# A change to a kernel

A Trainium2 kernel in raw Bass for eight cores. Each change is traced through the code before it is run; then its result is given, and at the end why.

## The inputs

From the reference program:

~~~python
kernel_name = 'mk_sandwich_d1_jaxref_r8_811da1'
~~~

The reference program's inputs, by name, type and shape, before any split over the cores:

~~~text
L0_attn_x: float32 [4, 1024, 128]
L0_attn_w_attn: float32 [384, 128]
L0_attn_b_attn: float32 [384]
L0_attn_w_proj: float32 [128, 128]
L0_attn_b_proj: float32 [128]
L0_attn_w_assign: float32 [64, 128]
L0_ffn_ln1_g: float32 [128]
L0_ffn_ln1_b: float32 [128]
L0_ffn_w_qkv: float32 [128, 384]
L0_ffn_b_qkv: float32 [384]
L0_ffn_w_o: float32 [128, 128]
L0_ffn_b_o: float32 [128]
L0_ffn_ln2_g: float32 [128]
L0_ffn_ln2_b: float32 [128]
L0_ffn_gate_w: float32 [128, 8]
L0_ffn_gate_b: float32 [8]
L0_ffn_W1: float32 [8, 128, 512]
L0_ffn_b1: float32 [8, 512]
L0_ffn_W2: float32 [8, 512, 128]
L0_ffn_b2: float32 [8, 128]
~~~

## The kernel

This version passes the check below. Parts that the changes do not touch are left out, as marked.

~~~python
import struct
from typing import Callable
from dataclasses import dataclass
import concourse.bass as bass
from concourse import mybir
from contextlib import ExitStack
P = 128
B, T, C = 4, 1024, 128
CORES = 8
OWN = B * T // CORES
H, D = 16, 8
HG, J = 4, 4
# ... lines 13 to 20 left out
PARTS = 3
PAIRS = [(1, 3), (1, 2), (1, 1), (2, 1), (3, 1), (2, 2)]
ROWS = len(PAIRS) * D
KROWS = ROWS + PARTS
MASKS = 64
# ... lines 26 to 28 left out
TABS = 8 + GS + 2 * KSPAN + NCL + NOCT
# ... lines 30 to 44 left out
class Chain:
    def __init__(self, eng, sem):
        self.eng, self.sem, self.n = eng, sem, 0
    def __call__(self, ins):
        self.n += 1
        ins.then_inc(self.sem, 1)
        self.eng.wait_ge(self.sem, self.n)
class Buffers:
    pass
def program(nc, A, out):
    ctx = ExitStack()
    v = Buffers()
    with ctx:
        def sb(name, shape, dt=fp32):
            return ctx.enter_context(nc.sbuf_tensor(name, shape, dt))
        v.sem = lambda name: ctx.enter_context(nc.semaphore(name))
        dram = lambda name, shape: nc.dram_tensor(name, shape, bf16, kind="Internal").ap()
        v.q1_dram, v.k1_dram = (dram(f"{n}_parts1", [2, PARTS, D, H, 512]) for n in "qk")
        v.c1_dram = dram("c_parts1", [PARTS, D, H, NCL])
        v.q2_dram, v.k2_dram = (dram(f"{n}_parts2", [H * D, len(PAIRS), w]) for n, w in (("q", OWN), ("k", T)))
        v.ps = ctx.enter_context(nc.psum_tensor("ps", [P, 8, 512], fp32))
        v.ident, v.identb = sb("ident", [P, P]), sb("identb", [P, P], bf16)
# ... lines 67 to 69 left out
        v.hT = sb("hT", [P, T])
        v.Qst = sb("Qst", [P, 2, HG, J, 512], bf16)
        v.Kst = sb("Kst", [P, HG, J, TK], bf16)
        v.K2 = v.Qst[:, 0, :, :, :].rearrange("p g j n -> p g (j n)").rearrange("p g (j n) -> p g j n", j=2)
        v.Q2 = sb("Q2", [P, HG, 2 * OWN], bf16)
        v.Vst = sb("Vst", [P, NT, H, HW])
        v.Vcl = sb("Vcl", [P, H // 2, 2 * HW])
        work = sb("work", [P, 2 * (T + TK) + PARTS * (T + TK) // 2])
# ... lines 78 to 81 left out
        v.QF, v.QR, v.KF, v.KR = (carve(w) for w in (T, T, TK, TK))
        v.Qp = carve(PARTS * T // 2).bitcast(bf16).rearrange("p (a n) -> p a n", a=PARTS)
        v.Kp = carve(PARTS * TK // 2).bitcast(bf16).rearrange("p (a n) -> p a n", a=PARTS)
        place[0] = 0
        v.ring = [carve(512) for _ in range(8)]
        v.Osb = [carve(512) for _ in range(2)]
        v.rec = carve(4 * J)
        v.hid = v.ring
        v.w1, v.w2 = sb("w1", [P, 3 * C]), sb("w2", [P, 3 * C])
        v.wp, v.wo = sb("wp", [P, C]), sb("wo", [P, C])
        v.bprow, v.borow = sb("bprow", [P, C]), sb("borow", [P, C])
        v.W1, v.W2 = sb("W1", [P, E, DFF]), sb("W2", [P, E, FC, C])
        v.b1T = sb("b1T", [P, E, FC])
        v.b2b = sb("b2b", [P, E, C])
        v.gw, v.gbrow, v.iota = sb("gw", [P, E]), sb("gbrow", [P, E]), sb("iota", [P, E])
        tabs = sb("tabs", [P, TABS])
        place[0] = 0
        def table(n):
            place[0] += n
            return tabs[:, place[0] - n:place[0]]
        v.tabs = tabs
        v.cols, v.qtab, v.ktab, v.ctab, v.ind = (table(n) for n in (8, GS, 2 * KSPAN, NCL, NOCT))
        (v.BQ1, v.BK1, v.BQ2, v.BK2, v.G1, v.B1, v.G2, v.B2) = range(8)
        v.bvrow = sb("bvrow", [P, 2, C])
        v.eps = sb("eps", [P, 1])
        v.stat, v.mv = sb("stat", [P, NT, 6]), sb("mv", [P, NT, 2])
# ... lines 108 to 113 stand in the diff
        v.Mpart = [sb(f"Mpart{i}", [P, PARTS * J * 4], bf16) for i in range(2)]
        v.MT = [sb(f"MT{i}", [PARTS * J * 4, P], bf16) for i in range(2)]
        v.was = sb("was", [P, NT, C])
        v.Y = v.was
        v.GL, v.red = sb("GL", [P, 6, NOWN, E]), sb("red", [P, 7, NOWN])
        v.EW = sb("EW", [P, NOWN, E])
        v.late = v.sem("late_loaded")
        v.experts_in = v.sem("experts_loaded")
        v.mask_loaded, v.maxima_set = v.sem("masks_loaded"), v.sem("maxima_rows_loaded")
        v.masked0, v.masked = v.sem("first_masks_copied"), v.sem("masks_copied")
        v.q_stored, v.k_stored = ([v.sem(f"{n}_parts_half{h}_stored") for h in range(2)] for n in "qk")
        v.c_stored, v.c_loaded = v.sem("cluster_parts_stored"), v.sem("cluster_parts_loaded")
# ... lines 126 to 132 stand in the diff
            @block.sync
            def _(sp):
                for stage in stages:
                    stage.sync(sp)
            @block.scalar
            def _(act):
# ... lines 139 to 141 left out
            def _(pool):
# ... lines 143 to 145 left out
            def _(dve):
# ... lines 147 to 149 left out
            def _(pe):
# ... lines 151 to 161 left out
def row_stats(dve, chain, v, src, n):
    for t in range(n):
        last = dve.bn_stats(v.stat[:, t, :], src(t))
    chain(last)
    for t in range(n):
        last = dve.bn_aggr(v.mv[:, t, :], v.stat[:, t, :])
# ... lines 168 to 185 stand in the diff
        rows = A["x"].rearrange("(t p) c -> p t c", p=P)
        for n in range(2):
            sp.dma_start(v.X[:, n * 4:n * 4 + 4, :], rows[:, n * 4:n * 4 + 4, :]).then_inc(S[f"x{n}"], 16)
        sp.dma_start(v.ident[:, :], A["c_ident"]).then_inc(S["ident"], 16)
        sp.dma_start(v.w1[:, :], A["w_qkv1"]).then_inc(S["w1"], 16)
        sp.dma_start(v.was[:, :, :], A["w_assign"].rearrange("(t p) c -> p t c", p=P)).then_inc(S["was"], 16)
        sp.dma_start(v.tabs[:, :], A["c_tabs"]).then_inc(S["tabs"], 16)
        sp.dma_start(v.Qst[0:MASKS, 0, 0, 0, :], qm[:, cols(0)]).then_inc(v.mask_loaded, 16)
        sp.dma_start(v.Kst[0:MASKS, 0, 0, :], km).then_inc(v.mask_loaded, 16)
        sp.dma_start(v.Qst[0:MASKS, 1, 0, 0, :], qm[:, cols(1)]).then_inc(v.mask_loaded, 16)
        sp.dma_start(v.Qst[MAX0:MAX1].rearrange("p h g j n -> p (h g j n)"), A["c_zeros"].bitcast(bf16))          .then_inc(v.maxima_set, 16)
        sp.dma_start(v.Kst[MAX0:MAX1].rearrange("p g j n -> p (g j n)"), A["c_ones"].bitcast(bf16)).then_inc(v.maxima_set, 16)
        sp.dma_start(v.bvrow[:, 0, :], A["b_v1"].partition_broadcast(P)).then_inc(S["bv"], 16)
        store(sp, 0)
    def store(eng, n):
        for a in range(PARTS):
            eng.wait_ge(ready["q", a], n + 1)
            eng.dma_start(v.q1_dram[n, a].rearrange("d h n -> h d n"), v.Qp[:, a, cols(n)]).then_inc(v.q_stored[n], 16)
            eng.wait_ge(ready["k", a], n + 1)
            eng.dma_start(v.k1_dram[n, a].rearrange("d h n -> h d n"), v.Kp[:, a, cols(n)]).then_inc(v.k_stored[n], 16)
    def copy_query_masks(act, g):
        first = 0 if g else 1
        act.activation(v.Qst[0:MASKS, 0, g, first:J], over(v.Qst[0:MASKS, 0, 0, 0, :], J - first), ACT.Copy)
    def copy_key_masks(act, g):
        first = 0 if g else 1
        act.activation(v.Kst[0:MASKS, g, first:J].bitcast(fp32), over(v.Kst[0:MASKS, 0, 0, :].bitcast(fp32), J - first),
                       ACT.Copy).then_inc(v.masked0, 1)
    def scalar(act):
        for n in range(2):
            act.wait_ge(S["aggr"], n + 1)
            act.activation(v.small[:, 0, n * 4:n * 4 + 4], v.mv[:, n * 4:n * 4 + 4, 1], ACT.Sqrt,
                           bias=v.eps[:, 0:1]).then_inc(S["root"], 1)
            if n:
                act.activation(v.small[:, 7, 0:1], v.eps[:, 0:1], ACT.Exp)
            act.wait_ge(S["turned"], n + 1)
            act.activation(v.hT[:, cols(n)], v.ps[:, n, :], ACT.Copy).then_inc(S["hT"], 1)
        act.wait_ge(v.mask_loaded, 48)
        copy_query_masks(act, 0)
        for n in range(2):
            act.wait_ge(S["qf"], n + 1)
            act.activation(v.Qp[:, 0, cols(n)], v.QF[:, cols(n)], ACT.Copy).then_inc(ready["q", 0], 1)
            act.wait_ge(S["kf"], n + 1)
            act.activation(v.Kp[:, 0, cols(n)], v.KF[:, cols(n)], ACT.Copy).then_inc(ready["k", 0], 1)
            if n == 0:
                act.wait_ge(S["shifted"], 1)
                act.activation(v.wT[:, :], v.sm[:, :], ACT.Exp).then_inc(S["ex"], 1)
                copy_key_masks(act, 0)
            else:
                act.wait_ge(S["cx_ps"], 1)
                act.activation(v.cxT[:, :].rearrange("p (a c) -> p a c", a=2), over(v.ps[:, 1, 0:NCL], 2), ACT.Copy)\
                   .then_inc(S["cx"], 1)
            act.wait_ge(S["qr"], n + 1)
            act.activation(v.Qp[:, 1, cols(n)], v.QR[:, cols(n)], ACT.Copy).then_inc(ready["q", 1], 1)
            act.wait_ge(S["kr"], n + 1)
            act.activation(v.Kp[:, 1, cols(n)], v.KR[:, cols(n)], ACT.Copy).then_inc(ready["k", 1], 1)
        for a in range(PARTS):
            act.wait_ge(v.kc_ready, a + 1)
            act.dma_start(v.c1_dram[a].rearrange("d h n -> h d n"), v.Kp[:, a, T:TK]).then_inc(v.c_stored, 16)
# ... lines 244 to 249 stand in the diff
        chain(pool.memset(v.Vcl[:, :, :], 0.0))
        chain(pool.memset(v.Vst[:, :, :, D:D + 1], 1.0))
        chain(pool.memset(v.Vcl[0:64, :, D:D + 1], 1.0))
# ... lines 253 to 272 stand in the diff
            dve.wait_ge(S[f"x{n}"], 16)
            for t in half:
                last = dve.bn_stats(v.stat[:, t, :], v.X[:, t, :])
            chain(last)
            for t in half:
                last = dve.bn_aggr(v.mv[:, t, :], v.stat[:, t, :])
            last.then_inc(S["aggr"], 1)
            dve.wait_ge(S["root"], n + 1)
            chain(dve.reciprocal(v.small[:, 1, n * 4:n * 4 + 4], v.small[:, 0, n * 4:n * 4 + 4]))
            for t in half:
                dve.tensor_scalar(v.XN[:, t, :], v.X[:, t, :], v.mv[:, t, 0:1], v.small[:, 1, t:t + 1],
                                  ALU.subtract, ALU.mult).then_inc(S["norm"], 1)
        dve.wait_ge(S["was"], 16)
        dve.wait_ge(S["norm"], NT)
        chain(dve.tensor_tensor(v.was[:, :, :], v.was[:, :, :], v.XN[:, :, :], ALU.mult))
        dve.tensor_reduce(v.lg[:, :], v.was[:, :, :], AX.X, ALU.add).then_inc(S["lg"], 1)
        def value_q(n):
            dve.wait_ge(S["q_ps"], n + 1)
            dve.scalar_tensor_tensor(grouped(v.QF[:, cols(n)]), grouped(v.ps[:, 2 + n, :]), v.cols[:, v.BQ1:v.BQ1 + 1],
                                     over(v.qtab, NG // 2), ALU.add, ALU.mult).then_inc(S["qf"], 1)
        def value_k(n):
            dve.wait_ge(S["k_ps"], n + 1)
            dve.scalar_tensor_tensor(grouped(v.KF[:, cols(n)]), grouped(v.ps[:, 4 + n, :]), v.cols[:, v.BK1:v.BK1 + 1],
                                     sliding(v.ktab, n * KSPAN, NG // 2, NCPG, GS), ALU.add, ALU.mult).then_inc(S["kf"], 1)
        def rest_q(n):
            dve.wait_ge(ready["q", 0], n + 1)
            dve.wait_ge(S["qf"], n + 1)
            dve.tensor_tensor(v.QR[:, cols(n)], v.QF[:, cols(n)], v.Qp[:, 0, cols(n)], ALU.subtract).then_inc(S["qr"], 1)
        def rest_k(n):
            dve.wait_ge(ready["k", 0], n + 1)
            dve.wait_ge(S["kf"], n + 1)
            dve.tensor_tensor(v.KR[:, cols(n)], v.KF[:, cols(n)], v.Kp[:, 0, cols(n)], ALU.subtract).then_inc(S["kr"], 1)
        def last_q(n):
            dve.wait_ge(ready["q", 1], n + 1)
            dve.wait_ge(S["qr"], n + 1)
            dve.tensor_tensor(v.Qp[:, 2, cols(n)], v.QR[:, cols(n)], v.Qp[:, 1, cols(n)], ALU.subtract)\
               .then_inc(ready["q", 2], 1)
        def last_k(n):
            dve.wait_ge(ready["k", 1], n + 1)
            dve.wait_ge(S["kr"], n + 1)
            dve.tensor_tensor(v.Kp[:, 2, cols(n)], v.KR[:, cols(n)], v.Kp[:, 1, cols(n)], ALU.subtract)\
               .then_inc(ready["k", 2], 1)
        dve.wait_ge(S["tabs"], 16)
# ... lines 316 to 321 left out
        dve.tensor_tensor(sm, lgT, over(v.sm2[:, 0, :], NTPC, 2), ALU.subtract).then_inc(S["shifted"], 1)
# ... lines 323 to 339 left out
        chain(dve.scalar_tensor_tensor(KC, v.ps[:, 4, 0:NCL], v.cols[:, v.BK1:v.BK1 + 1], v.ctab, ALU.add, ALU.mult))
        kc = lambda part: v.Kp[:, part, T:TK]
        dve.tensor_copy(kc(0), KC).then_inc(v.kc_ready, 1)
        dve.wait_ge(v.kc_ready, 1)
        chain(dve.tensor_tensor(v.KR[:, T:TK], KC, kc(0), ALU.subtract))
        dve.tensor_copy(kc(1), v.KR[:, T:TK]).then_inc(v.kc_ready, 1)
        dve.wait_ge(v.kc_ready, 2)
        dve.tensor_tensor(kc(2), v.KR[:, T:TK], kc(1), ALU.subtract).then_inc(v.kc_ready, 1)
        last_q(1)
        last_k(1)
        dve.wait_ge(S["ident"], 16)
        dve.tensor_copy(v.identb[:, :], v.ident[:, :])
        dve.wait_ge(S["bv"], 16)
        dve.wait_ge(S["v_ps"], 1)
        dve.wait_ge(S["const"], 5)
        dve.tensor_tensor(v.Vst[:, :, :, 0:D], bank(v, 6).rearrange("p (t h d) -> p t h d", t=NT, h=H),
                          over(v.bvrow[:, 0, :].rearrange("p (h d) -> p h d", h=H), NT), ALU.add)
        for i in range(2):
            rows = slice(64 * i, 64 * i + 64)
            pairs = lambda ap: ap.rearrange("p (k i d) -> p k i d", i=2, d=D)[:, :, i, :]
            last = dve.tensor_tensor(v.Vcl[rows, :, HW * i:HW * i + D], pairs(v.ps[rows, 4, P:2 * P]),
# ... lines 361 to 366 stand in the diff
                pe.wait_ge(S["norm"], t + 1)
                last = pe.transpose(v.ps[:, n, t % 4 * C:t % 4 * C + C], v.XN[:, t, :], v.ident[:, :])
            last.then_inc(S["turned"], 1)
            if n:
                pe.wait_ge(S["lg"], 1)
                pe.transpose(v.ps[0:NT, 0, 0:P], v.lg[:, :], v.ident[:, :]).then_inc(S["lgT"], 1)
            pe.wait_ge(S["w1"], 16)
            pe.wait_ge(S["hT"], n + 1)
            pe.matmul(v.ps[:, 2 + n, :], v.w1[:, 0:C], v.hT[:, cols(n)], start=True, stop=True).then_inc(S["q_ps"], 1)
            pe.matmul(v.ps[:, 4 + n, :], v.w1[:, C:2 * C], v.hT[:, cols(n)], start=True, stop=True).then_inc(S["k_ps"], 1)
        for t in range(NT):
            last = pe.matmul(v.ps[:, 6 + t // 4, t % 4 * C:t % 4 * C + C], v.hT[:, t * P:t * P + P],
                             v.w1[:, 2 * C:3 * C], start=True, stop=True)
        last.then_inc(S["v_ps"], 1)
        pe.wait_ge(S["wT"], 1)
        pe.transpose(v.ps[:, 0, 2 * P:2 * P + NT], v.sm[:, :], v.ident[0:NT, 0:NT]).then_inc(S["wback"], 1)
        pe.wait_ge(S["aw"], 1)
        for t in range(NT):
            at = t * NOCT
            last = pe.matmul(v.ps[:, 1, at:at + NOCT], v.XN[:, t, :], v.Aw[:, at:at + NOCT], start=True, stop=True)
        last.then_inc(S["cx_ps"], 1)
        pe.wait_ge(S["kf"], 1)
# ... lines 389 to 394 stand in the diff
def stacked_rows(row, n):
    return slice(MASKS + row * D, MASKS + (row + n) * D)
def load_queries(eng, v, h, gs, sem):
    for row, a, n in Q_STACK:
        src = v.q1_dram[h, a:a + n, :, gs.start * J:gs.stop * J, :].rearrange("a d j n -> (a d) (j n)")
        eng.dma_start(v.Qst[stacked_rows(row, n), h, gs].rearrange("p g j n -> p (g j n)"), src).then_inc(sem, 16)
def load_keys(eng, v, h, gs, sem):
    for row, a, n in K_STACK:
        src = v.k1_dram[h, a:a + n, :, gs.start * J:gs.stop * J, :].rearrange("a d j n -> (a d) j n")
        eng.dma_start(v.Kst[stacked_rows(row, n), gs, :, h * 512:h * 512 + 512].rearrange("p g j n -> p (g j) n"),
                      src).then_inc(sem, 16)
def load_clusters(eng, v):
    for row, a, n in K_STACK:
        eng.dma_start(v.Kst[stacked_rows(row, n), :, :, T:TK].rearrange("p g j n -> p (g j) n"),
                      v.c1_dram[a:a + n].rearrange("a d h n -> (a d) h n")).then_inc(v.c_loaded, 16)
def store_part(eng, dram, side, a, src):
    at = [i for i, pair in enumerate(PAIRS) if pair[side] == a + 1]
    step = at[1] - at[0] if len(at) > 1 else 1
# ... lines 413 to 424 stand in the diff
            (v.bprow[:, :], A["b_proj"].partition_broadcast(P)), (v.borow[:, :], A["b_o"].partition_broadcast(P)),
            (v.gw[:, :], A["gate_w"]),
            (v.gbrow[:, :], A["gate_b"].partition_broadcast(P)), (v.iota[:, :], A["c_iota"]),
            (v.b1T[:, :, :], A["b1T"]), (v.b2b[:, :, :].rearrange("p e c -> p (e c)"), A["b2"].partition_broadcast(P))]
def expert_loads(A, v):
    return [(v.W1[:, :, :], A["W1"].rearrange("e p f -> p e f")),
            (v.W2[:, :, :, :].rearrange("p e f c -> p (e f) c"), A["W2"].rearrange("e (f p) c -> p (e f) c", p=P))]
def attend1(A, v):
    S = {n: v.sem(f"a1_{n}") for n in (
        "s1_full", "s1_free", "chain", "split", "turn", "mt", "rows0", "rows1", "s2_full", "exp", "av", "osb",
        "over", "normed")}
    UNITS = 2 * HG
    QU = T // 2
    TILES = QU // P
    M = J * TILES
# ... lines 440 to 448 left out
    place = lambda u: (u % HG, u // HG)
    def order():
        steps, waiting, due = [], [], []
        pieces = 0
        def look_ahead(want, c=0):
            nonlocal pieces
            while pieces < min(want, UNITS * PIECES):
# ... lines 456 to 461 left out
                if pieces == UNITS * PIECES:
                    due.append((c + LAST_TURN_AFTER, "turn", UNITS - 1, 0))
# ... lines 464 to 471 left out
        for c in range(UNITS * CHUNKS):
# ... lines 473 to 480 left out
                    steps.append(event[1:])
        values(len(waiting))
        steps.extend(event[1:] for event in sorted(due))
        return steps
    STEPS = order()
# ... lines 486 to 491 stand in the diff
        sp.wait_ge(v.k_stored[0], 16 * PARTS)
        load_keys(sp, v, 0, slice(0, 1), v.k_loaded[0])
        load_queries(sp, v, 0, slice(1, HG), v.q_loaded[1])
        sp.wait_ge(v.c_stored, 16 * PARTS)
        load_clusters(sp, v)
        load_keys(sp, v, 0, slice(1, HG), v.k_loaded[1])
        for u in range(UNITS):
            g, h = place(u)
# ... lines 500 to 511 stand in the diff
        for s in range(SLOTS):
            sp.wait_ge(S[f"rows{s}"], 16 * (UNITS // SLOTS))
    def spare_bank(pe, turned, overs):
        for sem, n in (("mt", turned), ("normed", overs)):
            if n:
                pe.wait_ge(S[sem], n)
    def tensor(pe):
        n1 = n2 = turned = overs = 0
        for kind, u, k in STEPS:
            g, h = place(u)
            Q, K = v.Qst[0:MAX1, h, g], v.Kst[0:MAX1, g]
            if kind == "piece":
                if k == 0:
                    pe.wait_ge(v.q_loaded[2 if h else min(g, 1)], 16 * len(Q_STACK))
# ... lines 526 to 535 stand in the diff
                q0, k0 = k * P, h * 512 + k * P
                for j in range(J):
                    at = j % 2 * (P + NCL)
                    pe.matmul(banks[:, j // 2, at:at + P], Q[:, j, q0:q0 + P], K[:, j, k0:k0 + P],
                              start=True, stop=True)
                    last = pe.matmul(banks[:, j // 2, at + P:at + P + NCL], Q[:, j, q0:q0 + P],
                                     K[:, j, T:TK], start=True, stop=True)
                last.then_inc(S["s1_full"], 1)
                n1 += 1
            elif kind == "turn":
                pe.wait_ge(S["split"], u + 1)
                spare_bank(pe, turned, overs)
                pe.transpose(v.ps[0:PARTS * M, 7, 0:P // 2].bitcast(bf16), v.Mpart[u % SLOTS][:, 0:PARTS * M],
                             v.identb[:, :])\
                  .then_inc(S["turn"], 1)
                turned += 1
            elif kind == "chunk":
                if k == 0:
                    pe.wait_ge(S[f"rows{u % SLOTS}"], 16 * (u // SLOTS + 1))
# ... lines 555 to 557 left out
                if k < 2:
                    for i in range(2):
                        last = pe.matmul(o[64 * i:64 * i + 64, :], K[:, 2 * k + i, T:TK],
                                         Q[:, 2 * k + i, :], start=True, stop=True)
                else:
                    q0, k0 = (k - 2) * P, h * 512 + (k - 2) * P
                    for j in range(J):
                        last = pe.matmul(o[:, j * P:j * P + P], K[:, j, k0:k0 + P], Q[:, j, q0:q0 + P],
# ... lines 566 to 591 left out
    def vector(dve):
        chain = Chain(dve, S["chain"])
        n1 = 0
        for kind, u, k in STEPS:
            s = u % SLOTS
            if kind == "piece":
# ... lines 598 to 605 left out
                if k == PIECES - 1:
# ... lines 607 to 612 left out
                    dve.tensor_tensor(part[2], r, part[1], ALU.subtract).then_inc(S["split"], 1)
            elif kind == "turn":
                if u >= SLOTS:
                    dve.wait_ge(S[f"rows{s}"], 16 * (u // SLOTS))
                dve.wait_ge(S["turn"], u + 1)
                dve.tensor_copy(v.MT[s][0:PARTS * M, :], v.ps[0:PARTS * M, 7, 0:P // 2].bitcast(bf16))\
                   .then_inc(S["mt"], 1)
            elif kind == "over":
                g, h = place(u)
                dve.wait_ge(S["over"], u + 1)
                heads = v.ps[:, 7, 0:QU].rearrange("p (t j r) -> p t j r", t=TILES, j=J)
                chain(dve.reciprocal(v.rec[:, 0:M], v.ps[:, 7, 0:QU].rearrange("p (n r) -> p n r", r=HW)[:, :, D]))
                att = v.XN[:, h * TILES:h * TILES + TILES, g * J * D:(g + 1) * J * D]
                dve.tensor_tensor(att.rearrange("p t (j d) -> p t j d", j=J), heads[:, :, :, 0:D],
                                  over(v.rec[:, 0:M].rearrange("p (t j) -> p t j", j=J), D, 3), ALU.mult)\
                   .then_inc(S["normed"], 1)
    def scalar(act):
        n = 0
        for kind, u, k in STEPS:
# ... lines 632 to 638 left out
            elif kind == "copy":
# ... lines 640 to 642 left out
                act.activation(v.Osb[u % 2][:, 0:QU], v.ps[:, 6, 0:QU], ACT.Copy).then_inc(S["osb"], 1)
    return Stage(sync, scalar, nothing, vector, tensor)
def attend2(A, v):
    S = {n: v.sem(f"a2_{n}") for n in (
        "slot_full", "slot_free", "chain", "chain_pool", "joined", "split", "rows0", "rows1", "s2_full", "exp", "av", "osb")}
    cuts = [(128, 128, 128, 128)] + [(256, 256)] * (HG - 2) + [(256, 128, 128)]
    spans = [(g, sum(cuts[g][:i]), cuts[g][i]) for g in range(HG) for i in range(len(cuts[g]))]
# ... lines 650 to 657 stand in the diff
    TURN_AFTER, OVER_AFTER = 3, 1
    LAG, GROUP = 2, 2
    RING, BANKS = len(v.ring), 3
    SLOTS = 2
    def order():
        steps, waiting, due = [], [], []
        pieces = [(u, k) for u in range(UNITS) for k in range(pieces_of(u))]
        fills = [(u, k) for u in range(UNITS) for k in range(steps_of(u))]
        done = 0
        start = [sum(steps_of(w) for w in range(u)) for u in range(UNITS)]
        want = [max(sum(pieces_of(w) for w in range(u + 1)) for u in range(UNITS) if max(0, start[u] - LEAD) <= c)
# ... lines 669 to 684 left out
        for c, (u, k) in enumerate(fills):
# ... lines 686 to 690 left out
            steps.append(("fill", u, k))
# ... lines 692 to 706 left out
        steps.extend(("over", w, 0) for at, w in overs)
        return steps
    STEPS = order()
    slots = [(kind, u) for kind, u, k in STEPS if kind in ("piece", "turn", "over")]
    turned, normed = ([slots.index((kind, u)) + 1 for u in range(UNITS)] for kind in ("turn", "over"))
# ... lines 712 to 737 stand in the diff
                sp.dma_start(*heavy[u - 1]).then_inc(v.experts_in, 16)
        for s in range(SLOTS):
            sp.wait_ge(S[f"rows{s}"], sent[s])
    slot = lambda n: v.ps[:, n % 2 * 2:n % 2 * 2 + 2, :]
    rows_in = lambda u: 32 * (u // SLOTS + 1)
    def tensor(pe):
# ... lines 744 to 748 left out
        for kind, u, k in STEPS:
            g, q0, nq = spans[u]
            Q, K = stack(u), v.K2[:, g]
            if kind == "piece":
                if k == 0:
                    pe.wait_ge(v.stacked2[g], loads_of(g))
                banks = free_slot()
                t, jp, half = k // 4, k // 2 % 2, k % 2
                for i in range(2):
                    rows = slice(64 * i, 64 * i + KROWS)
                    last = pe.matmul(banks[:, i, :], Q[rows, jp, t * P:t * P + P],
                                     K[rows, jp, half * 512:half * 512 + 512], start=True, stop=True)
                last.then_inc(S["slot_full"], 1)
                n1 += 1
            elif kind == "turn":
                R = PARTS * 4 * tiles(u)
                pe.wait_ge(S["split"], u + 1)
# ... lines 766 to 769 left out
            elif kind == "fill":
                if k == 0:
                    pe.wait_ge(S[f"rows{u % SLOTS}"], rows_in(u))
# ... lines 773 to 775 left out
                for a in range(keys(u)):
                    for i in range(2):
                        rows = slice(64 * i, 64 * i + KROWS)
# ... lines 779 to 802 left out
    def vector(dve):
        chain = Chain(dve, S["chain"])
        n1 = 0
        for kind, u, k in STEPS:
            s = u % SLOTS
            g, q0, nq = spans[u]
# ... lines 809 to 812 left out
            if kind == "piece":
                t, jp, half = k // 4, k // 2 % 2, k % 2
# ... lines 815 to 819 left out
                if k == pieces_of(u) - 1:
                    M = 4 * tiles(u)
                    dve.wait_ge(S["slot_free"], n1)
                    if u >= SLOTS:
                        dve.wait_ge(S["split"], u - SLOTS + 1)
                    dve.tensor_tensor(v.Mneg[s][:, 0:M], v.Mhalf[s][:, 0, 0:M], v.Mhalf[s][:, 1, 0:M], ALU.min)\
                       .then_inc(S["joined"], 1)
            elif kind == "turn":
                R = PARTS * 4 * tiles(u)
                if u >= SLOTS:
                    dve.wait_ge(S[f"rows{s}"], rows_in(u - SLOTS))
# ... lines 831 to 845 left out
    def gpsimd(pool):
        chain = Chain(pool, S["chain_pool"])
        for u in range(UNITS):
            s, M = u % SLOTS, 4 * tiles(u)
            m, r = (x[s][:, 0:M].rearrange("p (i n) -> p i n", i=2) for x in (v.Mneg, v.Mres))
            by_part = v.Mpart[s][:, 0:PARTS * M].rearrange("p (i a n) -> p i a n", i=2, a=PARTS)
            part = [by_part[:, :, a, :] for a in range(PARTS)]
            pool.wait_ge(S["joined"], u + 1)
            if u >= SLOTS:
                pool.wait_ge(S["slot_free"], turned[u - SLOTS])
            chain(pool.tensor_copy(part[0], m))
            chain(pool.tensor_tensor(r, m, part[0], ALU.subtract))
            chain(pool.tensor_copy(part[1], r))
            pool.tensor_tensor(part[2], r, part[1], ALU.subtract).then_inc(S["split"], 1)
    def scalar(act):
        n = groups = 0
        for kind, u, k in STEPS:
            if kind == "fill":
# ... lines 864 to 872 left out
            elif kind == "copy":
                nq = spans[u][2]
# ... lines 875 to 877 left out
                act.activation(v.Osb[u % 2][:, 0:nq], v.ps[:, 7, 0:nq], ACT.Copy).then_inc(S["osb"], 1)
    return Stage(sync, scalar, gpsimd, vector, tensor)
def project(pe, v, t, w):
    return pe.matmul(v.ps[:, t, 0:C], v.hT[:, t * P:t * P + P], w[:, :], start=True, stop=True)
def prepare2(v):
    S = {n: v.sem(f"p2_{n}") for n in (
# ... lines 884 to 894 stand in the diff
        for n in range(2):
            for t in range(n * 4, n * 4 + 4):
                last = pe.transpose(v.ps[:, 6 + n, t % 4 * C:t % 4 * C + C], v.XN[:, t, :], v.ident[:, :])
            last.then_inc(S["att_turned"], 1)
        for t in range(NT):
# ... lines 900 to 902 left out
            project(pe, v, t, v.wp).then_inc(S["y_ps"], 1)
        for n in range(2):
            for t in range(n * 4, n * 4 + 4):
                pe.wait_ge(S["norm_s" if n else "norm"], t % 4 + 1)
                last = pe.transpose(v.ps[:, 2 + n, t % 4 * C:t % 4 * C + C], v.XN[:, t, :], v.ident[:, :])
# ... lines 908 to 922 stand in the diff
        for n, src in ((1, v.mv[:, :, 1]), (2, v.mv[:, :, 1]), (3, vz)):
            act.wait_ge(S["aggr"], n)
            act.activation(std, src, ACT.Sqrt, bias=v.eps[:, 0:1]).then_inc(S["root"], 1)
        act.wait_ge(S["aggr"], 4)
        for t in range(4, NT):
            act.activation(v.XN[:, t, :], v.X[:, t, :], ACT.Identity, bias=shift[:, t:t + 1], scale=rr[:, t:t + 1])\
               .then_inc(S["norm_s"], 1)
        act.wait_ge(S["turned"], 1)
        act.activation(v.hT[:, 0:512], v.ps[:, 2, :], ACT.Identity, bias=col(v.B1), scale=col(v.G1))\
# ... lines 932 to 950 stand in the diff
    def vector(dve):
        chain = Chain(dve, S["chain"])
        dve.wait_ge(S["att_turned"], 2)
        dve.tensor_copy(v.hT[:, 512:T], v.ps[:, 7, :]).then_inc(S["att1"], 1)
        for t in range(NT):
# ... lines 956 to 958 left out
            dve.tensor_tensor(v.Y[:, t, :], v.ps[:, t, 0:C], v.bprow[:, :], ALU.add).then_inc(S["y"], 1)
# ... lines 960 to 966 left out
        last.then_inc(S["aggr"], 1)
        dve.wait_ge(S["root"], 1)
        chain(dve.reciprocal(rstd, std))
        dve.tensor_tensor(v.shift1[:, :], v.mv[:, :, 0], rstd, ALU.mult)
        for t in range(NT):
            last = dve.scalar_tensor_tensor(v.X[:, t, :], v.Y[:, t, :], rstd[:, t:t + 1], v.X[:, t, :],
                                            ALU.mult, ALU.add)
        chain(last)
        row_stats(dve, chain, v, lambda t: v.X[:, t, :], NT).then_inc(S["aggr"], 1)
        dve.wait_ge(S["root"], 2)
        chain(dve.reciprocal(rz, std))
        chain(dve.tensor_tensor(vz, v.mv[:, :, 1], rz, ALU.mult))
        dve.tensor_tensor(vz, vz, rz, ALU.mult).then_inc(S["aggr"], 1)
        dve.wait_ge(S["root"], 3)
        chain(dve.reciprocal(r2, std))
        chain(dve.tensor_tensor(rr, rz, r2, ALU.mult))
        dve.scalar_tensor_tensor(shift, v.mv[:, :, 0], -1.0, rr, ALU.mult, ALU.mult).then_inc(S["aggr"], 1)
        for t in range(4):
            dve.tensor_scalar(v.XN[:, t, :], v.X[:, t, :], v.mv[:, t, 0:1], rr[:, t:t + 1],
                              ALU.subtract, ALU.mult).then_inc(S["norm"], 1)
        for t in range(NOWN):
            dve.tensor_scalar(v.Z[:, t, :], v.X[:, t, :], v.mv[:, t, 0:1], rz[:, t:t + 1], ALU.subtract, ALU.mult)\
               .then_inc(S["z"], 1)
        dve.wait_ge(S["turned"], 2)
        dve.tensor_scalar(v.hT[:, 512:T], v.ps[:, 3, :], col(v.G1), col(v.B1), ALU.mult, ALU.add)\
# ... lines 992 to 1012 stand in the diff
        "att_turned", "att", "y_ps", "chain", "aggr", "root", "norm", "turned", "hT", "added")}
    std, rstd = v.small[:, 0, 0:NOWN], v.small[:, 1, 0:NOWN]
    col = lambda k: v.cols[:, k:k + 1]
    v.routed = S["hT"]
    def tensor(pe):
        pe.wait_ge(v.attended2, v.n_attended2)
        for t in range(NOWN):
            last = pe.transpose(v.ps[:, 4, t * C:t * C + C], v.XN[:, t, :], v.ident[:, :])
# ... lines 1021 to 1024 left out
        for t in range(NOWN):
            pe.wait_ge(S["norm"], t + 1)
            last = pe.transpose(v.ps[:, 5, t * C:t * C + C], v.XN[:, t, :], v.ident[:, :])
        last.then_inc(S["turned"], 1)
    def scalar(act):
        act.wait_ge(S["att_turned"], 1)
        act.activation(v.hT[:, 0:OWN], v.ps[:, 4, :], ACT.Copy).then_inc(S["att"], 1)
        act.wait_ge(S["aggr"], 1)
        act.activation(std, v.mv[:, 0:NOWN, 1], ACT.Sqrt, bias=v.eps[:, 0:1]).then_inc(S["root"], 1)
        act.wait_ge(S["turned"], 1)
        act.activation(v.hT[:, 0:OWN], v.ps[:, 5, :], ACT.Identity, bias=col(v.B2), scale=col(v.G2))\
           .then_inc(S["hT"], 1)
    def vector(dve):
        chain = Chain(dve, S["chain"])
        for t in range(NOWN):
            dve.wait_ge(S["y_ps"], t + 1)
            dve.tensor_tensor(v.Z[:, t, :], v.Z[:, t, :], v.ps[:, t, 0:C], ALU.add).then_inc(S["added"], 1)
# ... lines 1042 to 1048 left out
        last.then_inc(S["aggr"], 1)
        dve.wait_ge(S["root"], 1)
        chain(dve.reciprocal(rstd, std))
        for t in range(NOWN):
            dve.tensor_scalar(v.XN[:, t, :], v.Z[:, t, :], v.mv[:, t, 0:1], rstd[:, t:t + 1],
                              ALU.subtract, ALU.mult).then_inc(S["norm"], 1)
    return Stage(nothing, scalar, nothing, vector, tensor)
def experts(v, out):
    S = {n: v.sem(f"e_{n}") for n in (
# ... lines 1058 to 1093 left out
    def scalar(act):
# ... lines 1095 to 1104 left out
        for t in range(NOWN):
            act.wait_ge(S["aggr"], t + 1)
            act.activation(std[:, t:t + 1], v.mv[:, t, 1:2], ACT.Sqrt, bias=v.eps[:, 0:1]).then_inc(S["root"], 1)
    def vector(dve):
        chain = Chain(dve, S["chain"])
        def finish(t):
            dve.wait_ge(S["root"], t + 1)
# ... lines 1112 to 1114 left out
            dve.scalar_tensor_tensor(v.Z[:, t, :], v.X[:, t, :], v.shift1[:, t:t + 1], v.Z[:, t, :],
                                     ALU.subtract, ALU.add).then_inc(S["fin"], 1)
# ... lines 1117 to 1129 left out
        dve.tensor_tensor(delta, m2, m1, ALU.subtract).then_inc(S["delta"], 1)
# ... lines 1131 to 1146 left out
        for e in range(E):
            if e + 1 < E:
                add_b2(e + 1)
            for t in range(NOWN):
# ... lines 1151 to 1156 left out
                if e == E - 1:
# ... lines 1158 to 1160 left out
                    dve.bn_aggr(v.mv[:, t, :], v.stat[:, t, :]).then_inc(S["aggr"], 1)
# ... lines 1162 to 1167 left out
    def sync(sp):
        for t in range(NOWN):
            sp.wait_ge(S["fin"], t + 1)
            sp.dma_start(out[t * P:t * P + P, :], v.Z[:, t, :]).then_inc(S["stored"], 16)
        sp.wait_ge(S["stored"], 16 * NOWN)
# ... lines 1173 to 1203 left out
def kernel(**inputs):
# ... lines 1205 to 1220 left out
    for core in range(CORES):
        b, half = core // 2, core % 2
# ... lines 1223 to 1229 left out
    A = {n[3:]: nc.dram_tensor(n, x.shape, mybir.dt.from_np(x.dtype), kind="ExternalInput").ap()
# ... lines 1231 to 1235 left out
~~~

## The check

Each version is built for the chip and then run in the instruction-level simulator with its race detector on. The run must end, and the outputs must be finite and agree with the reference within bounds. A version can fail by a data race, a semaphore race, a deadlock, NaN or inf, wrong values, a read of memory that it has not written, or a refusal by the build. The simulator fills memory that was never written with NaN and refuses most reads of bytes that still belong to an earlier tile.

## Change 1, to the kernel above

~~~diff
--- before.py
+++ after.py
@@ -108,6 +108,7 @@
         v.small, v.shift1 = sb("small", [P, 8, NT]), sb("shift1", [P, NT])
         v.lg, v.wt = sb("lg", [P, NT]), sb("wt", [P, NT])
         v.sm, v.wT, v.sm2 = sb("sm", [NT, P]), sb("wT", [NT, P]), sb("sm2", [NT, 2, E])
+        v.fill = sb("fill", [P, 512], bf16)
         v.Aw, v.cxT = sb("Aw", [P, NCL]), sb("cxT", [P, P])
         v.Mneg, v.Mres = ([sb(f"{n}{i}", [P, J * 4]) for i in range(2)] for n in ("Mneg", "Mres"))
         v.Mhalf = [sb(f"Mhalf{i}", [P, 2, J * 4]) for i in range(2)]
@@ -126,7 +127,7 @@
         v.q_loaded, v.k_loaded = ([v.sem(f"{n}_stacked{i}_loaded") for i in range(3)] for n in "qk")
         v.parts_ready = {(n, a): v.sem(f"{n}_part{a}_ready") for n in "qk" for a in range(PARTS)}
         v.kc_ready = v.sem("cluster_parts_ready")
-        v.stored2 = v.sem("parts2_stored")
+        v.stored_q2, v.stored_k2 = v.sem("query_parts2_stored"), v.sem("key_parts2_stored")
         v.stacked2 = [v.sem(f"stack2_{g}_loaded") for g in range(HG)]
         stages = [prepare1(A, v), attend1(A, v), prepare2(v), attend2(A, v), route(v), experts(v, out)]
         with nc.Block() as block:
@@ -168,18 +169,22 @@
     return last
 def bank(v, i, n=2):
     return v.ps[:, i:i + n, :].rearrange("p a n -> p (a n)")
+def keep_busy(pe, v, i, n):
+    for _ in range(n):
+        pe.matmul(v.ps[:, i, :], v.fill[:, 0:P], v.fill[:, :], start=True, stop=True)
 def sliding(ap, at, n, step, width):
     a = ap[:, at:at + width]
     return bass.AP(a.tensor, a.offset, [a.ap[0], [step, n], [1, width]])
 def prepare1(A, v):
     S = {n: v.sem(f"p1_{n}") for n in (
-        "x0", "x1", "ident", "w1", "was", "tabs", "bv", "const", "chain", "aggr", "root", "norm", "turned", "hT",
+        "fill", "x0", "x1", "ident", "w1", "was", "tabs", "bv", "const", "chain", "aggr", "root", "norm", "turned", "hT",
         "q_ps", "k_ps", "v_ps", "lg", "lgT", "shifted", "ex", "wT", "wback", "aw", "cx_ps", "cx", "ck",
         "qf", "kf", "qr", "kr", "kc", "values")}
     qm, km = A["c_qrows"].bitcast(bf16), A["c_krows"].bitcast(bf16)
     cols = lambda n: slice(n * 512, n * 512 + 512)
     KC = v.KF[:, T:TK]
     ready = v.parts_ready
+    v.zero_rows, v.n_zero_rows = S["const"], 7
     grouped = lambda ap: ap.rearrange("p (g s) -> p g s", s=GS)
     flat = lambda ap: ap.rearrange("p g j n -> p (g j) n")
     def sync(sp):
@@ -244,6 +249,13 @@
         copy_query_masks(act, 1)
         copy_key_masks(act, 1)
         store(act, 1)
+        for g in (2, 3):
+            copy_query_masks(act, g)
+            copy_key_masks(act, g)
+        act.wait_ge(v.q_stored[1], 16 * PARTS)
+        load_queries(act, v, 1, slice(0, HG), v.q_loaded[2])
+        act.wait_ge(v.k_stored[1], 16 * PARTS)
+        load_keys(act, v, 1, slice(0, HG), v.k_loaded[2])
     def gpsimd(pool):
         chain = Chain(pool, S["const"])
         chain(pool.memset(v.Vst[:, :, :, D:HW], 0.0))
@@ -253,20 +265,17 @@
         chain(pool.memset(v.Vcl[64:P, :, HW + D:HW + D + 1], 1.0))
         pool.wait_ge(S["values"], 1)
         pool.wait_ge(v.mask_loaded, 48)
-        for g in (2, 3):
-            for j in range(J):
-                pool.tensor_copy(v.Qst[0:MASKS, 0, g, j], v.Qst[0:MASKS, 0, 0, 0, :])
-                last = pool.tensor_copy(v.Kst[0:MASKS, g, j].bitcast(fp32), v.Kst[0:MASKS, 0, 0, :].bitcast(fp32))
-            last.then_inc(v.masked, 1)
+        pool.wait_ge(v.first_maxima, 2)
         for g in range(HG):
             for j in range(0 if g else 1, J):
                 last = pool.tensor_copy(v.Qst[0:MASKS, 1, g, j], v.Qst[0:MASKS, 1, 0, 0, :])
             last.then_inc(v.masked, 1)
-        pool.wait_ge(v.masked, 2 + HG)
+        pool.wait_ge(v.masked, HG)
         for rows in (slice(HW, 2 * HW), slice(3 * HW, P)):
             chain(pool.memset(v.Q2[rows].bitcast(fp32), 0.0))
     def vector(dve):
         chain = Chain(dve, S["chain"])
+        dve.memset(v.fill[:, :], 1.0).then_inc(S["fill"], 1)
         dve.memset(v.eps[:, :], EPS)
         for n in range(2):
             half = range(n * 4, n * 4 + 4)
@@ -361,6 +370,8 @@
                                      pairs(v.bvrow[rows, 0, :]), ALU.add)
         last.then_inc(S["values"], 1)
     def tensor(pe):
+        pe.wait_ge(S["fill"], 1)
+        keep_busy(pe, v, 7, 14)
         pe.wait_ge(S["ident"], 16)
         for n in range(2):
             for t in range(n * 4, n * 4 + 4):
@@ -389,6 +400,8 @@
         pe.wait_ge(S["cx"], 1)
         pe.matmul(v.ps[:, 4, 0:NCL], v.w1[:, C:2 * C], v.cxT[:, 0:NCL], start=True, stop=True)
         pe.matmul(v.ps[:, 4, P:2 * P], v.cxT[:, :], v.w1[:, 2 * C:3 * C], start=True, stop=True).then_inc(S["ck"], 1)
+        pe.wait_ge(S["qf"], 2)
+        keep_busy(pe, v, 3, 36)
     return Stage(sync, scalar, gpsimd, vector, tensor)
 Q_STACK = ((0, 0, 1), (1, 0, 1), (2, 0, 2), (4, 1, 2))
 K_STACK = ((0, 0, 3), (3, 0, 2), (5, 0, 1))
@@ -413,12 +426,14 @@
     return eng.dma_start(dram[:, at[0]:at[-1] + 1:step, :], over(src, len(at)))
 def head_rows(dram, g):
     return dram[g * J * D:(g + 1) * J * D].rearrange("(j d) i n -> (d i) j n", j=J)
-def store_all(sp, qd, kd, v, S, stored, nq, nk):
+def store_all(sp, v, S):
     for a in range(PARTS):
         sp.wait_ge(S[f"q{a + 1}"], 1)
-        store_part(sp, qd, 0, a, v.Qp[:, a, 0:nq]).then_inc(stored, 16)
-        sp.wait_ge(S[f"k{a + 1}"], 1)
-        store_part(sp, kd, 1, a, v.Kp[:, a, 0:nk]).then_inc(stored, 16)
+        store_part(sp, v.q2_dram, 0, a, v.Qp[:, a, 0:OWN]).then_inc(v.stored_q2, 16)
+        for n in range(2):
+            sp.wait_ge(S[f"k{a + 1}"], n + 1)
+            store_part(sp, v.k2_dram[:, :, n * 512:n * 512 + 512], 1, a, v.Kp[:, a, n * 512:n * 512 + 512])\
+                .then_inc(v.stored_k2, 16)
 def late_loads(A, v):
     return [(v.bvrow[:, 1, :], A["b_v2"].partition_broadcast(P)), (v.w2[:, :], A["w_qkv2"]),
             (v.wp[:, :], A["w_proj"]), (v.wo[:, :], A["w_o"]),
@@ -486,6 +501,7 @@
     late = late_loads(A, v)
     v.n_late = 16 * len(late)
     v.attended1, v.n_attended1 = S["normed"], UNITS
+    v.first_maxima = S["split"]
     def sync(sp):
         sp.wait_ge(v.q_stored[0], 16 * PARTS)
         load_queries(sp, v, 0, slice(0, 1), v.q_loaded[0])
@@ -500,12 +516,6 @@
             sp.wait_ge(S["mt"], u + 1)
             sp.dma_start(v.Qst[MAX0:MAX1, h, g].rearrange("p j (t q) -> p (j t) q", q=P),
                          v.MT[u % SLOTS][0:PARTS * M, :]).then_inc(S[f"rows{u % SLOTS}"], 16)
-            if u == 0:
-                sp.wait_ge(v.q_stored[1], 16 * PARTS)
-                load_queries(sp, v, 1, slice(0, HG), v.q_loaded[2])
-            if u == 1:
-                sp.wait_ge(v.k_stored[1], 16 * PARTS)
-                load_keys(sp, v, 1, slice(0, HG), v.k_loaded[2])
             if u == 3:
                 for dst, src in late:
                     sp.dma_start(dst, src).then_inc(v.late, 16)
@@ -526,10 +536,10 @@
                     pe.wait_ge(v.k_loaded[2 if h else min(g, 1)], 16 * len(K_STACK))
                     pe.wait_ge(v.c_loaded, 16 * len(K_STACK))
                     pe.wait_ge(v.maxima_set, 32)
-                    if u < 2:
+                    if h == 0:
                         pe.wait_ge(v.masked0, u + 1)
                     else:
-                        pe.wait_ge(v.masked, u - 1)
+                        pe.wait_ge(v.masked, g + 1)
                 if n1 >= 2:
                     pe.wait_ge(S["s1_free"], n1 - 1)
                 banks = v.ps[:, n1 % 2 * 2:n1 % 2 * 2 + 2, :]
@@ -650,8 +660,13 @@
     UNITS = len(spans)
     tiles = lambda u: spans[u][2] // P
     keys = lambda u: 512 // spans[u][2]
-    stack = lambda u: v.Q2[:, spans[u][0]][:, 2 * spans[u][1]:2 * spans[u][1] + 2 * spans[u][2]].rearrange("p (j n) -> p j n", j=2)
-    loads_of = lambda g: 16 * 2 * (1 + sum(span[0] == g for span in spans))
+    by_head = lambda g: max(cuts[g]) == P
+    def stack(u):
+        g, q0, nq = spans[u]
+        if by_head(g):
+            return v.Q2[:, g].rearrange("p (j n) -> p j n", j=2)[:, :, q0:q0 + nq]
+        return v.Q2[:, g, 2 * q0:2 * q0 + 2 * nq].rearrange("p (j n) -> p j n", j=2)
+    loads_of = lambda g: 16 * 2 * (1 + (1 if by_head(g) else len(cuts[g])))
     steps_of = lambda u: NT // keys(u) * 2
     pieces_of = lambda u: tiles(u) * 2 * 2
     LEAD, TURN_LEAD = 6, 3
@@ -712,26 +727,37 @@
     heavy = expert_loads(A, v)
     v.attended2, v.n_attended2 = S["slot_free"], len(slots)
     def sync(sp):
-        def load(g):
-            for i in range(2):
-                rows = slice(64 * i, 64 * i + ROWS)
-                for u in range(UNITS):
-                    if spans[u][0] == g:
-                        q0, nq = spans[u][1:]
-                        sp.dma_start(stack(u)[rows, :, :], head_rows(v.q2_dram, g)[:, i::2, q0:q0 + nq])\
-                          .then_inc(v.stacked2[g], 16)
+        halves = [(i, slice(64 * i, 64 * i + ROWS)) for i in range(2)]
+        def queries(g):
+            for i, rows in halves:
+                src = head_rows(v.q2_dram, g)[:, i::2, :]
+                if by_head(g):
+                    sp.dma_start(v.Q2[rows, g].rearrange("p (j n) -> p j n", j=2), src).then_inc(v.stacked2[g], 16)
+                else:
+                    for u in range(UNITS):
+                        if spans[u][0] == g:
+                            q0, nq = spans[u][1:]
+                            sp.dma_start(stack(u)[rows, :, :], src[:, :, q0:q0 + nq]).then_inc(v.stacked2[g], 16)
+        def keys_of(g):
+            for i, rows in halves:
                 sp.dma_start(v.K2[:, g][rows, :, :], head_rows(v.k2_dram, g)[:, i::2, :]).then_inc(v.stacked2[g], 16)
-        sp.wait_ge(v.stored2, 16 * 2 * PARTS)
+        sp.wait_ge(v.zero_rows, v.n_zero_rows)
+        sp.wait_ge(v.stored_q2, 16 * PARTS)
+        queries(0)
+        sp.wait_ge(v.stored_k2, 16 * 2 * PARTS)
         sp.wait_ge(v.ones_rows, v.n_ones_rows)
-        for g in range(HG):
-            load(g)
+        keys_of(0)
+        for g in range(1, HG):
+            queries(g)
+            keys_of(g)
         sent = [0, 0]
         for u in range(UNITS):
             g, q0, nq = spans[u]
             R = PARTS * 2 * tiles(u)
             sp.wait_ge(S["slot_free"], turned[u])
             for i in range(2):
-                sp.dma_start(stack(u)[64 * i + ROWS:64 * i + KROWS, :, :].rearrange("p j (t q) -> p (j t) q", q=P),
+                into = stack(u)[64 * i + ROWS:64 * i + KROWS, :, :]
+                sp.dma_start(into if nq == P else into.rearrange("p j (t q) -> p (j t) q", q=P),
                              v.MT[u % SLOTS][i * R:i * R + R, :]).then_inc(S[f"rows{u % SLOTS}"], 16)
             sent[u % SLOTS] += 32
             if u in (1, 2):
@@ -884,11 +910,11 @@
         "att_turned", "att0", "att1", "y_ps", "y", "z", "chain", "aggr", "root", "norm", "norm_s", "turned", "hT", "hTv",
         "q_ps", "k_ps", "v_ps", "qf", "kf", "q1", "k1",
         "qr", "kr", "q2", "k2", "q3", "k3", "const")}
-    qd, kd = v.q2_dram, v.k2_dram
     v.ones_rows, v.n_ones_rows = S["const"], 2
     Q, QR, K, KR = v.QF[:, 0:OWN], v.QR[:, 0:OWN], v.KF[:, 0:T], v.KR[:, 0:T]
     std, rstd, rz, vz, r2, rr, shift = (v.small[:, k, :] for k in range(7))
     col = lambda k: v.cols[:, k:k + 1]
+    half = lambda n: slice(n * 512, n * 512 + 512)
     def tensor(pe):
         pe.wait_ge(v.late, v.n_late)
         pe.wait_ge(v.attended1, v.n_attended1)
@@ -908,15 +934,17 @@
             last.then_inc(S["turned"], 1)
         pe.wait_ge(S["hT"], 1)
         pe.matmul(v.ps[:, 0, :], v.w2[:, 0:C], v.hT[:, 0:OWN], start=True, stop=True).then_inc(S["q_ps"], 1)
-        pe.wait_ge(S["hTv"], 1)
         for n in range(2):
-            last = pe.matmul(v.ps[:, 4 + n, :], v.w2[:, C:2 * C], v.hT[:, n * 512:n * 512 + 512],
-                             start=True, stop=True)
-        last.then_inc(S["k_ps"], 1)
+            if n:
+                pe.wait_ge(S["hTv"], 1)
+            pe.matmul(v.ps[:, 4 + n, :], v.w2[:, C:2 * C], v.hT[:, n * 512:n * 512 + 512],
+                      start=True, stop=True).then_inc(S["k_ps"], 1)
         for t in range(NT):
             last = pe.matmul(v.ps[:, 6 + t // 4, t % 4 * C:t % 4 * C + C], v.hT[:, t * P:t * P + P],
                              v.w2[:, 2 * C:3 * C], start=True, stop=True)
         last.then_inc(S["v_ps"], 1)
+        pe.wait_ge(S["y"], 2)
+        keep_busy(pe, v, 1, 40)
     def scalar(act):
         act.wait_ge(S["att_turned"], 1)
         act.activation(v.hT[:, 0:512], v.ps[:, 6, :], ACT.Copy).then_inc(S["att0"], 1)
@@ -932,19 +960,18 @@
            .then_inc(S["hT"], 1)
         act.wait_ge(S["qf"], 1)
         act.activation(v.Qp[:, 0, 0:OWN], Q, ACT.Copy).then_inc(S["q1"], 1)
-        act.wait_ge(S["kf"], 1)
-        act.activation(v.Kp[:, 0, 0:T], K, ACT.Copy).then_inc(S["k1"], 1)
         act.wait_ge(S["qr"], 1)
         act.activation(v.Qp[:, 1, 0:OWN], QR, ACT.Copy).then_inc(S["q2"], 1)
-        act.wait_ge(S["kr"], 1)
-        act.activation(v.Kp[:, 1, 0:T], KR, ACT.Copy).then_inc(S["k2"], 1)
+        for a, of, src in ((0, "kf", K), (1, "kr", KR)):
+            for n in range(2):
+                act.wait_ge(S[of], n + 1)
+                act.activation(v.Kp[:, a, half(n)], src[:, half(n)], ACT.Copy).then_inc(S[f"k{a + 1}"], 1)
     def gpsimd(pool):
         chain = Chain(pool, S["const"])
         pool.wait_ge(v.attended1, v.n_attended1)
         for rows in (slice(HW, 2 * HW), slice(3 * HW, P)):
             chain(pool.memset(v.Qst[rows, 0].bitcast(fp32), TWO_ONES))
-        pool.wait_ge(S["q2"], 1)
-        pool.tensor_tensor(v.Qp[:, 2, 0:OWN], QR, v.Qp[:, 1, 0:OWN], ALU.subtract).then_inc(S["q3"], 1)
+        pool.wait_ge(S["k3"], 2)
         pool.wait_ge(S["z"], NOWN)
         pool.wait_ge(v.late, v.n_late)
         pool.tensor_tensor(v.Z[:, :, :], v.Z[:, :, :], over(v.borow[:, :], NOWN), ALU.add)
@@ -992,21 +1019,31 @@
            .then_inc(S["hTv"], 1)
         dve.wait_ge(S["q_ps"], 1)
         dve.tensor_scalar(Q, v.ps[:, 0, :], col(v.BQ2), None, ALU.add).then_inc(S["qf"], 1)
-        dve.wait_ge(S["k_ps"], 1)
-        dve.tensor_scalar(K, bank(v, 4), col(v.BK2), None, ALU.add).then_inc(S["kf"], 1)
+        def key_value(n):
+            dve.wait_ge(S["k_ps"], n + 1)
+            dve.tensor_scalar(K[:, half(n)], v.ps[:, 4 + n, :], col(v.BK2), None, ALU.add).then_inc(S["kf"], 1)
+        key_value(0)
         dve.wait_ge(S["q1"], 1)
         dve.wait_ge(S["qf"], 1)
         dve.tensor_tensor(QR, Q, v.Qp[:, 0, 0:OWN], ALU.subtract).then_inc(S["qr"], 1)
-        dve.wait_ge(S["k1"], 1)
-        dve.wait_ge(S["kf"], 1)
-        dve.tensor_tensor(KR, K, v.Kp[:, 0, 0:T], ALU.subtract).then_inc(S["kr"], 1)
-        dve.wait_ge(S["k2"], 1)
-        dve.tensor_tensor(v.Kp[:, 2, 0:T], KR, v.Kp[:, 1, 0:T], ALU.subtract).then_inc(S["k3"], 1)
+        key_value(1)
+        for n in range(2):
+            dve.wait_ge(S["k1"], n + 1)
+            dve.wait_ge(S["kf"], n + 1)
+            dve.tensor_tensor(KR[:, half(n)], K[:, half(n)], v.Kp[:, 0, half(n)], ALU.subtract).then_inc(S["kr"], 1)
+            if n == 0:
+                dve.wait_ge(S["q2"], 1)
+                dve.wait_ge(S["qr"], 1)
+                dve.tensor_tensor(v.Qp[:, 2, 0:OWN], QR, v.Qp[:, 1, 0:OWN], ALU.subtract).then_inc(S["q3"], 1)
+        for n in range(2):
+            dve.wait_ge(S["k2"], n + 1)
+            dve.wait_ge(S["kr"], n + 1)
+            dve.tensor_tensor(v.Kp[:, 2, half(n)], KR[:, half(n)], v.Kp[:, 1, half(n)], ALU.subtract).then_inc(S["k3"], 1)
         dve.wait_ge(S["v_ps"], 1)
         dve.tensor_tensor(v.Vst[:, :, :, 0:D], bank(v, 6).rearrange("p (t h d) -> p t h d", t=NT, h=H),
                           over(v.bvrow[:, 1, :].rearrange("p (h d) -> p h d", h=H), NT), ALU.add)
     def sync(sp):
-        store_all(sp, qd, kd, v, S, v.stored2, OWN, T)
+        store_all(sp, v, S)
     return Stage(sync, scalar, gpsimd, vector, tensor)
 def route(v):
     S = {n: v.sem(f"r_{n}") for n in (
~~~

### Trace

1. The hunks, in order.
- A new SBUF buffer `fill` [128,512] bf16, 1 KiB per partition.
- `stored2` is split into `stored_q2` and `stored_k2`.
- `keep_busy` issues n matmuls into a named bank. There is a new semaphore "fill" and the names `zero_rows`, `n_zero_rows`=7.
- prepare1 scalar: mask copies for g=2,3, then the loads of half 1 into `Qst[..,1]` and Kst columns 512:1024.
- prepare1 gpsimd: the g=2,3 block goes, a wait on `first_maxima` comes, and the `masked` total falls to HG.
- prepare1 vector and tensor: memset of `fill`, 14 matmuls in bank 7, 36 in bank 3.
- `store_all`: keys in halves.
- attend1: `first_maxima`=split, two load blocks removed from sync, mask waits by h.
- attend2: `by_head` layout of Q2, `loads_of`, load order, the `into` pattern.
- prepare2: keys in halves on PE, ACT, DVE; 40 matmuls in bank 1; `q3` moves from Pool to DVE.

2. `fill`. `dve.memset(v.fill[:, :], 1.0).then_inc(S["fill"], 1)` writes all 128x512, and PE does `pe.wait_ge(S["fill"], 1)` before the first `keep_busy`. Operands are [128,128] and [128,512] bf16. The output is 512 fp32, one bank, as the Trainium skill's PSUM page allows. Two semaphores are added; the SBUF sum cannot be formed, and growth is 1 KiB.

3. Does any `keep_busy` bank still have a reader? Bank 7 at the start: its first other writer is the `v_ps` matmul, also PE with `start=True`, and DVE reads it after `v_ps`. Bank 3: `value_q(1)` reads `v.ps[:, 3, :]` and makes qf 2; PE waits `S["qf"], 2`. Bank 1 in prepare2: DVE reads `v.ps[:, t, 0:C]` for t=1 and makes y 2; PE waits for exactly that. Later piece writes in banks 0-3 come from PE, and the skill's TensorE page says its matmuls complete in program order.

4. Mask counts in attend1. `copy_key_masks` increments `masked0` for g=0,1,2,3 on ACT. PE for u=0 needs 1, u=2 needs 3, u=3 needs 4, with g=u because `place(u)` is (u % 4, u // 4). The query copy precedes the key copy on ACT, a strict FIFO queue by the PSUM page. For g=2, `first` is 0, so all four j are written. For u=4..7 the wait is `masked` ≥ g+1 = 1..4, and Pool makes one increment for each of four g. Kst masks for those units were already awaited with h=0. Totals agree.

5. Can Pool's `pool.wait_ge(v.first_maxima, 2)` close a cycle? `split` reaches 2 when DVE finishes the pieces of units 0 and 1. Those need `masked0` ≥ 2 from ACT, loads from sync, and `maxima_set`; none needs a Pool increment after this point. Pool's five memsets (const 5) come earlier, so DVE's `S["const"], 5` is met. The name is read when `gpsimd` runs inside the block, after `attend1(A, v)` has set it. No cycle forms.

6. ACT's new loads. `store(act, 1)` issues three query and three key stores, so `q_stored[1]` and `k_stored[1]` reach 48 = 16*PARTS. ACT waits for each before reading `q1_dram[1]` and `k1_dram[1]`. These stores need `ready[...,2]` ≥ 2 from `last_q(1)`/`last_k(1)` on DVE, which do not wait for anything ACT does afterward. `q_loaded[2]` gets 4 DMAs, 64; `k_loaded[2]` gets 3, 48; PE waits for those totals. Destinations are partitions from 64 up, Qst half 1 and Kst columns 512:1024: no h=0 piece reads them, and masks lie in partitions 0:64. Only half 1's loads have moved from sync.

7. Aliasing: `Osb` and `rec` lie over Qp. ACT now passes both half-1 store waits before any attend1 write of `Osb`, and DVE's `rec` write follows ACT work through "over". Half 0 is waited by sync before the loads that PE waits for. That suspicion goes away.

8. Zero rows of Q2. Pool's chain makes 5 printed memsets (D:HW, Vcl 0, D:D+1, Vcl[0:64], Vcl[64:P]) and then 2 for Q2: 7. Sync waits `v.zero_rows` ≥ 7 before `queries(0)`, whose rows 0:48 and 64:112 overlap memset rows, on the reading that HW is 32, as the rows `slice(HW, 2*HW)` and `slice(3*HW, P)` fit. The overwrite is ordered.

9. prepare2, by hand. PE: q_ps 1; k_ps 1 on bank 4 from hT columns 0:512, covered by hT ≥ 1; then hTv, k_ps 2 on bank 5. DVE: hTv was issued before qf, so PE proceeds. DVE qf, kf 1, waits q1, qr, kf 2, waits k1 ≥ 1, kr 1, waits q2, q3, waits k1 ≥ 2, kr 2, then k3 twice after k2 ≥ 1, 2. ACT: q1, q2 (qr), k1 twice (kf 1, 2), k2 twice (kr 1, 2). Each wait has its producer earlier on the other queue. Each read-after-write on DVE has its own wait (`S["qf"]`, `S["qr"]`, `S["kf"]`, `S["kr"]`). Bank 4 was read by the y step of t=4, long before hT. DVE reads bank 4 while PE fills bank 5: different banks.

10. Stores. Queries: 3 increments of 16, wait 48. Keys: a=0..2 with n=0,1 makes 6, wait `16 * 2 * PARTS` = 96. Sync waits k(a+1) ≥ n+1, and the stored half is the one that increment covers. Only full totals are awaited, so early engine completions of another DMA cannot meet them.
Pool's `S["k3"], 2` delays only the Z addition; nothing in the key chain needs Pool after ones_rows.

11. Attend2's layout. cuts[0] is four of 128, so `by_head(0)`; groups 1 to 3 have maximum 256. For u=1, `stack` is Q2[:,0] as [128,2,1024/2] sliced 128:256, shape [128,2,128]. `queries(0)` writes [48,2,512] from `head_rows(...)[:, i::2, :]`, [48,2,512], into the same view. Loads: 2 halves x (1+1) x 16 = 64 = `loads_of(0)`. Group 1: 2 x (1+2) x 16 = 96, and six DMAs are issued. Group 3: 2 x (1+3) x 16 = 128, eight DMAs. Tile index t is 0 when nq is 128, so `Q[rows, jp, 0:128]` stays inside.

12. Maxima rows: for nq=128, R=6, `into` is [3,2,128], source 6 rows of MT; j then q, the same order as before with t of size 1. Its columns, q0:q0+128 and 512+q0 onward, belong to unit u alone, so other units' pieces do not overlap. Part of the fill branch is left out; its visible `rows` and `Q` use the same view.

13. `keys_of(0)` writes Qst half 0 after `ones_rows` 2, itself after `attended1`. `queries(0)` runs ahead of that, but Q2 has no attend1 reader. V banks 6 and 7: fills wait for `rows`, which follows DVE's turn copy, issued after the V addition.

14. No fault emerged. The riskiest new access is Q2's early query load over Pool's zeroed rows; `sp.wait_ge(v.zero_rows, v.n_zero_rows)` closes it. Residual doubt sits in the omitted fill lines, which must accept a strided `stack(u)`, and in the unformed space sum. The forecast is a pass.

Verdict before the run: it passes the check (chance of passing: 88 in 100).

### Result

The version passed the check. It also gave the right result on a Trainium2 chip.

## Why change 1 passed

A near version failed with a data race:

~~~text
RaceCondition: Single-core race (core 0)
WRITE(Q2) without proper synchronization with prior op WRITE(Q2) which is Pool instruction #25, but this WRITE is only synchronized with Pool instructions through #24. The current op is SDMA packets on HWDGE queue of SP (qSPDynamicHW) engines 0,1,2,3,4,5,6,7,8,9,10,11,12,13,14,15 (#63 on engine 0).
Prior Instruction I-928 :  PL Memset wait:S[masks_copied]>=4 out=[dt.float32@Q2_set+65536:[[2048, 32], [1, 2048]]] mode=Const constant=0  update:S[p1_const]++1
[cut]
~~~

From that version to this one:

~~~diff
--- before.py
+++ after.py
@@ -185,4 +185,5 @@
     KC = v.KF[:, T:TK]
     ready = v.parts_ready
+    v.zero_rows, v.n_zero_rows = S["const"], 7
     grouped = lambda ap: ap.rearrange("p (g s) -> p g s", s=GS)
     flat = lambda ap: ap.rearrange("p g j n -> p (g j) n")
@@ -741,4 +742,5 @@
             for i, rows in halves:
                 sp.dma_start(v.K2[:, g][rows, :, :], head_rows(v.k2_dram, g)[:, i::2, :]).then_inc(v.stacked2[g], 16)
+        sp.wait_ge(v.zero_rows, v.n_zero_rows)
         sp.wait_ge(v.stored_q2, 16 * PARTS)
         queries(0)
~~~

The weak place is the query load that now starts early. In attend2's `sync`, `queries(0)` writes Q2 rows 0:48 and 64:112, while Pool's last two chained memsets zero rows `slice(HW, 2 * HW)` and `slice(3 * HW, P)`. The message fixes HW: an offset of 65536 elements over a row of 2048 is partition 32, with 32 partitions. The first memset therefore covers 32:64 and meets the load in 32:48.

In the passing kernel the loads stood behind `sp.wait_ge(v.ones_rows, v.n_ones_rows)`, met by later Pool memsets. The change moves group 0's queries ahead of that wait and takes `q3` off Pool, so the query stores no longer carry an order from Pool's two Q2 memsets. What remains in the near version likely goes through PE's wait on `masked`, which fits "only synchronized with Pool instructions through #24". The memset I-928, Pool #25, comes after `masks_copied` reaches 4.

`sp.wait_ge(v.zero_rows, v.n_zero_rows)` asks for 7: five V memsets plus these two, each incrementing `p1_const` on completion. The deciding rule is that two writes of the same bytes, here by Pool and by SP's DMA, need proper synchronization between them, as the message puts it. The near version on a chip: not run.

The trace in hindsight. The forecast was right. Step 8 decided it: five memsets plus two make 7, and the wait stands before `queries(0)`. It took HW as 32 from a reading of the slices; the message's 65536 / 2048 = 32 confirms that. Step 14 named this same access as the riskiest. One statement in step 12 is false in part: the columns q0:q0+128 and 512+q0 onward hold only for group 0. The two 128-query units of group 3 are not `by_head`, so their view is the block `2 * q0:2 * q0 + 2 * nq`. That block also belongs to one unit alone, so the step's conclusion stands. Recounted: 48 for `stored_q2`, 96 for `stored_k2`, 64, 96 and 128 for `loads_of` of groups 0, 1 and 3. Step 12 leaned on left-out fill lines, and step 14 left the space sum open; the build and the run settle both for this version.

To carry over. When a load is moved ahead of a wait, list every earlier writer and reader of its destination rows, memsets on other engines included, and check that a remaining wait covers each of them, by its own count or through a chain of waits.
